# A change to a kernel

A Trainium2 kernel in raw Bass. Each change is traced through the code before it is run; then its result is given, and at the end why.

## The inputs

The reference program's inputs, by name, type and shape:

~~~text
L0_attn_x: float32 [4, 1024, 256]
L0_attn_Wq: float32 [256, 256]
L0_attn_Wk: float32 [256, 256]
L0_attn_Wv: float32 [256, 256]
L0_attn_Wg: float32 [256, 16]
L0_attn_bg: float32 [16]
L0_attn_Wo: float32 [256, 256]
L0_attn_bo: float32 [256]
L0_ffn_gate_w: float32 [8, 256]
L0_ffn_w_gate: float32 [8, 256, 176]
L0_ffn_w_up: float32 [8, 256, 176]
L0_ffn_w_down: float32 [8, 176, 256]
L0_ffn_shgate_w: float32 [256]
L0_ffn_shw_gate: float32 [256, 352]
L0_ffn_shw_up: float32 [256, 352]
L0_ffn_shw_down: float32 [352, 256]
~~~

## The kernel

This version passes the check below. Parts that the changes do not touch are left out, as marked.

~~~python
import concourse.bass as bass
from concourse import mybir
from collections import namedtuple
from contextlib import ExitStack
import numpy as np
F32 = mybir.dt.float32
F32R = mybir.dt.float32r
U32 = mybir.dt.uint32
I32 = mybir.dt.int32
ALU = mybir.AluOpType
ACT = mybir.ActivationFunctionType
AX = mybir.AxisListType
B, L, D = 4, 1024, 256
HEADS, DH = 16, 16
E, HE, HS = 8, 176, 352
P = 128
KD = D // P
GT = 4
GN = GT * P
NT = B * L // P
NG = NT // GT
# ... lines 22 to 29 left out
SLOTS = 2 * NT + E - 1
ROWS = B * L
ES = ROWS + P
RW = D + 4
# ... lines 34 to 36 left out
REST = HE - P
# ... lines 38 to 67 left out
    c[:, C_PAR] = (p // DH) % 2 == 0
    c[:, C_PAR + 1] = (p // DH) % 2 == 1
    c[:, C_TOK:C_TOK + NT + PADS] = 2 * (np.arange(NT + PADS)[None, :] * P + p[:, None])
    c[:, C_OWN:C_OWN + GT] = (p[:, None] // 32) == np.arange(GT)[None, :]
    c[:, C_ROW:C_ROW + E] = np.arange(E) * ES - 1
    for ao in range(2 * 2):
        c[:, C_PAIR + ao * 4:C_PAIR + ao * 4 + 4] = ((p[:, None] // 32) == np.arange(4)[None, :]) * ((p[:, None] // DH) % 2 == ao % 2)
    c[:, C_SEG:C_SEG + E * GT] = np.arange(E * GT)[None, :] % GT != 0
    for q in range(P):
        if q % 32 < HEADS:
            h = NATURAL[q % 32]
            c[q, C_EXP + h * DH:C_EXP + (h + 1) * DH] = 1.0
    return c
def bc(ap, axis, n):
    v = ap.unsqueeze(axis)
    s = list(v.shape)
    s[axis] = n
    return v.broadcast_to(s)
Use = namedtuple("Use", "bank n full")
Norm = namedtuple("Norm", "kind g f slot before xn used")
RINGS = {"feed": dict(T=(0, 1, 2), GU=(3, 4, 5), PY=(6, 7)),
         "experts": dict(T=(0, 1, 2, 3, 4), G=(5, 6, 7)),
         "attend": dict(T=(5, 6, 7), O=(4,), R=(4,), W=(0,), D=(1,))}
WHEN = dict(scores=0.0, mask=0.15, select=0.3, turn_copy=-0.55, back=1.25, attend=1.35, proj=-1.65, rope=-1.55, v_copy=-1.2,
            rope_sum=-1.3, turn=-0.6, values=0.5, ocopy=0.7, wo_turn=1.72, wo_copy=1.75, state=0.76, phi_exp=-1.1, state_sum=0.85, state_scale=0.9, state_wide=1.5,
            wo=1.95, phi=-0.8, wo_add=1.98, tile_stats=-8.1, tile_stats2=2.85, sum=-12.5, bias=-1.1,
            stats=-5.1, power=-5.05, scale=-4.7, xt=-4.15, xt_copy=-4.1, xt_low=-4.05, beta=-2.7, beta_tanh=-2.6, beta_decay=-2.5, decay=-1.9, decay_read=-1.85)
WHEN2 = dict(stats=5.9, power=5.95, scale=6.3, xt=6.75, xt_copy=6.8, xt_low=6.85, gap=0.05, rout=7.6, rout_copy=7.65, rturn=7.75, top=7.8, top_tanh=7.9, rank=8.75, place=8.95, scatter=9.9, every=1.0)
FEED = dict(split=-1.2, split_every=0.17, stats=-3.0, power=-2.95, scale=-2.6, half=0.1, xt=-2.0, xt_copy=-1.95, xt_low=-1.9, gap=0.15, rout=-1.5, rout_copy=-1.48, rturn=-1.45, top=-1.4, top_tanh=-1.3,
            rank=-1.0, place=-0.9, scatter=-0.8, every=0.2, unit=0.0, unit_every=0.155, table=0.2, ends=0.3, slots=0.6, blank=-1.6, fixed=1.0, low_dve=5.0)
# ... lines 98 to 106 stand in the diff
EARLY, LATE = (0, 1, 7, 2), (3, 4, 5, 6)
def getr(table, key):
    return table.setdefault(key, [])
class Plan:
    def __init__(self):
        self.steps, self.at, self.norms = [], {}, []
        self.uses, self.fulls = [0] * 8, [0] * 8
        self.turn = {}
# ... lines 115 to 127 stand in the diff
        self.fulls[b] += kind not in ("PY", "O")
        if kind in ("W", "D"):
            self.at["masked", key] = self.scored
    def add(self, name, *a):
        self.steps.append((name, a))
    def norm(self, kind, g, f, slot, last):
        ring = (0,) if kind == "A" else ((0, 1, 2), (1, 3))[f]
        turn = self.xn_turn.get((kind, f), 0)
        xn = ring[turn % len(ring)]
        self.xn_turn[kind, f] = turn + 1
        self.norms.append([kind, g, f, slot, self.slot_last.get(slot), xn, self.xn_last.get(xn)])
        self.xn_last[xn] = len(self.norms) - 1
        self.slot_last[slot] = last
        return len(self.norms) - 1
    def xt(self, r, k):
        self.take(("xt", r, k))
        self.add("xt", r, k)
        self.add("xt_copy", r, k)
        self.add("xt_low", r, k)
    def rout(self, r):
        self.take(("rout", r))
        self.add("rout", r)
        self.add("rout_copy", r)
        self.take(("rturn", r))
        self.add("rturn", r)
        self.add("top", r)
        self.add("top_tanh", r)
    def before(self, f, g):
        r = getr(self.rs, (f, g))
        slot = SLOT_OF[f][g] if f == 0 else ROUTE_SLOT
        return [lambda: (r.append(self.norm("F", g, f, slot, ("gu", f, g, 1, 2) if f == 0 else ("rout", len(self.norms)))), self.add("stats", r[0]), self.add("power", r[0])),
                lambda: self.add("scale", r[0], 0), lambda: self.add("scale", r[0], 1)]
    def route(self, f, g):
        r = getr(self.rs, (f, g))
        return ([lambda: self.xt(r[0], 0), lambda: self.xt(r[0], 1), lambda: self.rout(r[0]), lambda: self.add("weights", r[0]),
                 lambda: (self.take(("rank", r[0])), self.add("rank", r[0])), lambda: self.add("place", r[0])]
                + [lambda c=c: self.add("scatter", r[0], c) for c in range(GT)])
    def shared(self, f, g):
        return [lambda hf=hf, j=j: self.unit(f, g, hf, j) for hf in range(2) for j in range(3)]
    def unit(self, f, g, hf, j):
        m = self.units
        self.units += 1
        self.take(("gu", f, g, hf, j), "GU")
        self.add("gate_up", f, g, SLOT_OF[f][g], hf, j, m)
        self.unit_key.append(("gu", f, g, hf, j))
        self.low.append(self.low_on)
        if self.pending:
            self.add("hidden", self.pending[-1][4], self.pending[-1][3])
        if len(self.pending) == LAG:
            self.down()
        self.pending.append((f, g, hf, j, m))
    def down(self):
        f, g, hf, j, m = self.pending.pop(0)
        if j == 0:
            self.take(("py", f, g, hf), "PY")
        self.add("down", f, g, hf, j, m)
        if j == 2:
            self.add("shared_add", f, g, hf, m)
    def flush(self):
        if self.pending:
# ... lines 188 to 204 stand in the diff
            if 0 <= j - 2 < SLOTS:
                self.take(("y", f, j - 2))
                self.add("expert_down", f, j - 2)
            if j + 2 < SLOTS:
# ... lines 209 to 230 stand in the diff
            self.add("store", g)
    def sums(self, f, groups):
        for k, g in enumerate(groups):
            self.add("sum", f, g, 0)
            if k:
                self.add("sum", f, groups[k - 1], 1)
        self.add("sum", f, groups[-1], 1)
    def first(self):
        items, w = [], FEED
        def on(at, step):
            items.append((at, len(items), step))
        self.add("load", 0)
        self.add("load", 1)
        for k in range(NP):
            on(w["split"] + k * w["split_every"], lambda k=k: (self.add("split", k), self.add("load", k + 2) if k + 2 < NP else None))
        on(w["split"] + NP * w["split_every"], lambda: self.add("lows_store"))
        for g in range(NG):
            r = getr(self.rs, (0, g))
            on(g + w["stats"], lambda g=g, r=r: (r.append(self.norm("F", g, 0, SLOT_OF[0][g], ("gu", 0, g, 1, 2))), self.add("stats", r[0])))
            on(g + w["power"], lambda r=r: self.add("power", r[0]))
            for h in range(2):
                on(g + w["scale"] + h * w["half"], lambda r=r, h=h: self.add("scale", r[0], h))
            for k in range(KD):
                on(g + w["xt"] + k * w["gap"], lambda r=r, k=k: (self.take(("xt", r[0], k)), self.add("xt", r[0], k)))
                for name in ("xt_copy", "xt_low"):
                    on(g + w[name] + k * w["gap"], lambda r=r, k=k, name=name: self.add(name, r[0], k))
            on(g + w["rout"], lambda r=r: (self.take(("rout", r[0])), self.add("rout", r[0])))
            on(g + w["rout_copy"], lambda r=r: self.add("rout_copy", r[0]))
            on(g + w["rturn"], lambda r=r: (self.take(("rturn", r[0])), self.add("rturn", r[0])))
            for name in ("top", "top_tanh"):
                on(g + w[name], lambda r=r, name=name: self.add(name, r[0]))
            on(g + w["rank"], lambda r=r: (self.take(("rank", r[0])), self.add("rank", r[0])))
            on(g + w["place"], lambda r=r: self.add("place", r[0]))
            for c in range(GT):
                on(g + w["scatter"] + c * w["every"], lambda r=r, c=c: self.add("scatter", r[0], c))
        units = [s for g in range(NG) if g not in RAMP for s in self.shared(0, g)]
        for k, unit in enumerate(units):
            on(w["unit"] + k * w["unit_every"], unit)
        last = NG - 1 + w["table"]
        on(w["blank"], lambda: self.add("blank"))
        for f in range(2):
            on(w["fixed"] + f, lambda f=f: self.add("fixed", f))
        on(last, lambda: (self.take(("count", 0)), self.add("count", 0)))
        on(last + w["ends"], lambda: self.add("ends", 0))
        on(last + w["slots"], lambda: self.add("slots", 0))
        for at, _, step in sorted(items, key=lambda x: x[:2]):
# ... lines 277 to 283 stand in the diff
            def step():
                if before is not None:
                    before()
                self.add(name, *[a[0] if isinstance(a, list) else a for a in args])
            items.append((at + WHEN[name], len(items), step))
        def take(key, kind="T"):
            return lambda: self.take((key[0], *[a[0] if isinstance(a, list) else a for a in key[1:]]), kind)
        def on(at, step):
            items.append((at, len(items), step))
        self.add("attend_start")
        self.add("halve")
        self.sums(0, (0, 1))
        for g in range(2, NG):
            put("sum", 4 * g, 0, g, 0)
            put("sum", 4 * g + 2, 0, g, 1)
        for n in range(NT):
            g, c = n // GT, n % GT
            put("tile_stats", n, 0, g, c)
            put("proj", n, n, before=lambda n=n: (self.take(("qk", n)), self.take(("v", n))))
            for name in ("rope", "v_copy", "rope_sum", "phi_exp", "phi", "turn_copy", "mask", "select", "ocopy", "attend", "wo_copy", "wo_add"):
                put(name, n, n)
            put("turn", n, n, before=take(("turn", n)))
            put("scores", n, n, before=lambda n=n: self.score(n))
            put("values", n, n, before=take(("o", n), "O"))
            put("back", n, n, before=take(("back", n), "R"))
            put("wo_turn", n, n, before=take(("wo_turn", n), "W"))
            put("wo", n, n, before=take(("wo", n)))
            if n < NT - B:
                put("state", n, n, before=take(("ds", n), "D"))
                put("state_sum", n, n)
# ... lines 314 to 340 left out
                    on(n + w[name] + k * w["gap"], lambda r=r, k=k, name=name: self.add(name, r[0], k))
            on(n + w["xt_low"] + w["gap"], lambda r=r, g=g: self.add("xt_store", r[0], g))
            on(n + w["rout"], lambda r=r: (self.take(("rout", r[0])), self.add("rout", r[0])))
            on(n + w["rout_copy"], lambda r=r: self.add("rout_copy", r[0]))
            on(n + w["rturn"], lambda r=r: (self.take(("rturn", r[0])), self.add("rturn", r[0])))
            for name in ("top", "top_tanh"):
                on(n + w[name], lambda r=r, name=name: self.add(name, r[0]))
            on(n + w["rank"], lambda r=r: (self.take(("rank", r[0])), self.add("rank", r[0])))
            on(n + w["place"], lambda r=r: self.add("place", r[0]))
            for c in range(GT):
                on(n + w["scatter"] + c * w["every"], lambda r=r, c=c: self.add("scatter", r[0], c))
        for n, g in ((NT - 2, 0), (NT, 1), (NT + 1, 2), (NT + 1, 3)):
            on(n, lambda g=g: self.add("xt_load", g))
        self.low_on = "dve"
        for k, unit in enumerate(fill):
            on(UNITS["fill"] + k * UNITS["fill_every"], unit)
        on(UNITS["fill"] + len(fill) * UNITS["fill_every"], self.flush)
        on(UNITS["fill"] + len(fill) * UNITS["fill_every"], lambda: self.enter("attend"))
        units = [s for g in EARLY for s in self.shared(1, g)]
        on(UNITS["after"], lambda: self.enter("feed"))
        for k, unit in enumerate(units[:AFTER_UNITS]):
            on(UNITS["after"] + k * UNITS["after_every"], unit)
        for _, _, step in sorted(items, key=lambda x: x[:2]):
            step()
        units = units[AFTER_UNITS:]
        self.take(("count", 1))
        self.add("count", 1)
        for s in units[:1]:
            s()
        self.add("ends", 1)
# ... lines 371 to 377 stand in the diff
    def score(self, n):
        self.at["scores", n] = tuple(self.uses[:4])
        self.scored = n + 1
    def enter(self, phase):
        self.phase = phase
def mix(first, second, between):
    n, m = len(first), len(second)
    done = 0
    for k, s in enumerate(first):
        s()
        while done * n < (k + 1) * m and done < m:
            second[done]()
            done += 1
        between()
NP = 2 + E // 2 + E // 2 + KD
def run(plan, parts):
    for name, a in plan.steps:
        if name in parts:
            parts[name](*a)
def build(nc, x_d, wq_d, wk_d, wv_d, wg_d, bg_d, wo_d, bo_d, gw_d, eg_d, eu_d, ed_d, sgw_d, sg_d, su_d, sd_d, c_d, rows_d, y_d, xt_d, lows_d, out_d):
    plan = Plan()
    at, units, norms = plan.at, plan.unit_key, [Norm(*n) for n in plan.norms]
    ctx = ExitStack()
    with ctx:
        def sb(name, shape, dt=F32):
            return ctx.enter_context(nc.sbuf_tensor(name, shape, dt))
        def sem(name):
            return ctx.enter_context(nc.semaphore(name))
        X = sb("X", [P, NT, D])
        CN = sb("CN", [P, C_ALL])
        SGU = [sb(f"SGU{k}", [P, 2, KD, HS], F32R) for k in "hl"]
        SD = [sb(f"SD{k}", [P, 3, D], F32R) for k in "hl"]
        EGU = [sb(f"EGU{k}", [P, E, KD, 2 * HE], F32R) for k in "hl"]
# ... lines 411 to 435 left out
        EJ = sb("EJ", [P, SLOTS + 1])
        YIDX = sb("YIDX", [P, 8], U32)
        EID = sb("EID", [1, SLOTS + 1], I32)
        SRC = sb("SRC", [1, SLOTS + 1], I32)
        NEI = sb("NEI", [1, E], I32)
        SLOTW, ZN = 2 * KD * GN, 10 * KD * GN
        ZH = ZN + 3 * GT * RW
        ZT = ZH + 2 * GT * D
        SIZE = ZT + 1536 + 480
        with nc.sbuf_tensor("MEMR", [P, SIZE], F32R) as MEMR:
            pass
        MEM = sb("MEM", [P, SIZE])
        def zone(a, b):
            top = [a]
            def part(n, dt=F32):
                x = top[0]
                top[0] += n
                assert top[0] <= b, (top, b)
                return MEM[:, x:x + n] if dt == F32 else MEMR[:, x:x + n]
            return part
        part = zone(0, ZN)
        LOWS = EGU[1][:, E - AWAY:E, :, :].rearrange("p e k n -> p (e k n)")
        SLOT = [MEMR[:, k * SLOTW:(k + 1) * SLOTW] for k in range(5)] + [LOWS[:, 0:SLOTW]]
        XT = [[m[:, k * KD * GN:(k + 1) * KD * GN].rearrange("p (k n) -> p k n", k=KD) for k in range(2)] for m in SLOT]
        part = zone(ZN, ZH)
        XN = [part(GT * RW).rearrange("p (c d) -> p c d", c=GT) for _ in range(3)]
        part = zone(ZH, ZT)
        HH = [part(HALF, F32R) for _ in range(3)]
        HL = [part(HALF, F32R) for _ in range(3)]
        TH = [part(HALF) for _ in range(2)]
        part = zone(3 * SLOTW, ZN)
        STG = [part(1408) for _ in range(2)]
        part = zone(ZT, ZT + 1536)
        CMPE = part((SLOTS + 1) * E).rearrange("p (j e) -> p j e", e=E)
        TILES, CUM, LEAP = (part(E) for _ in range(3))
        SRCF = part(SLOTS + 1)[0:1, :]
        FILL = sb("FILL", [P, RW + PADS - 1])[:, :]
        part = zone(ZT + 1536, SIZE)
        HOT = part(2 * GT * E).rearrange("p (k t e) -> p k t e", k=2, e=E)
        TMP = part(2 * GT * E).rearrange("p (k t e) -> p k t e", k=2, e=E)
# ... lines 476 to 486 stand in the diff
        QK = [part(2 * D) for _ in range(2)]
        VF = [part(HEADS * VW + VP - VW) for _ in range(3)]
        VA = [f[:, 0:HEADS * VW].rearrange("p (h d) -> p h d", d=VW) for f in VF]
        XN.append(part(GT * RW).rearrange("p (c d) -> p c d", c=GT))
        part = zone(ZT, ZT + 1536)
        QT = [part(2 * P).rearrange("p (a t) -> p a t", a=2) for _ in range(2)]
        OT = part(4 * P)
        BT, DP = part(P), part(P)
        EN = part(GT)
        IDEC = [part(GT * HEADS).rearrange("p (c h) -> p c h", c=GT) for _ in range(2)]
        PT = [part(2 * GT).rearrange("p (a c) -> p a c", a=2) for _ in range(3)]
        DN, RD = part(HEADS), part(HEADS)
        part = zone(ZH - GT * RW, ZH)
        KM = [part(4 * P).rearrange("p (a o t) -> p a o t", a=2, o=2) for _ in range(2)]
        part = zone(SLOTW, 2 * SLOTW)
        AMS = part(16 * P).rearrange("p (b i t) -> p b i t", b=4, i=4)
        part = zone(ZH, ZT)
        U = [part(4 * VW).rearrange("p (a n) -> p a n", a=2) for _ in range(B)]
        UW = [part(HEADS * VW).rearrange("p (i b d) -> p i b d", i=4, b=4) for _ in range(B)]
        Y = part(D).rearrange("p (h d) -> p h d", d=DH)
        YT = part(D).rearrange("p (k t) -> p k t", k=KD)
        PSA = ctx.enter_context(nc.psum_tensor("PSA", [P, 8 * 512], F32))
        PS = [PSA[:, k * 512:(k + 1) * 512] for k in range(8)]
        SCORES = PSA[:, 0:4 * 512].rearrange("p (b i t) -> p b i t", b=4, i=4)
        ident = CN[:, C_ID:C_ID + P]
        causal = CN[:, C_CAUSAL:C_CAUSAL + P]
        ones = CN[:, C_ONES:C_ONES + P]
        iota = CN[:, C_IOTA:C_IOTA + P]
        tok = CN[:, C_TOK:C_TOK + NT + PADS]
        rope = CN[:, C_ROPE:C_ROPE + CB * 16].rearrange("p (t c) -> p t c", c=16)
# ... lines 517 to 527 left out
        s_xts, s_xtl = [[sem(f"xt{g}_{k}") for g in range(NG)] for k in ("kept", "loaded")]
        s_zero, s_blank, s_fill, s_yidx = sem("filler_cleared"), sem("filler_ready"), sem("fillers_stored"), sem("result_rows")
        s_gap, s_e2, s_hot = sem("gap"), sem("top2_tanh"), sem("members")
        s_th, s_hh, s_hl, s_hv, s_dn = sem("gate_tanh"), sem("hidden_high"), sem("hidden_low"), sem("hidden_low_vector"), sem("down_done")
# ... lines 532 to 552 left out
        def ready(eng, key):
            u = at[key]
            eng.wait_ge(s_full[u.bank], u.full + 1)
            return PS[u.bank]
# ... lines 557 to 575 left out
        for e in range(0, E, 2):
# ... lines 577 to 580 left out
            pieces.append((ld, [(P, 0, 4 * 2 * HE, EGU, 3 + e)]))
        for e in range(0, E, 2):
            ld = [(P, 0, 2 * D, 2, ed_d[e:e + 2, 0:P, :].rearrange("e p d -> p e d")),
                  (REST, 2 * D, 4 * D, 2, ed_d[e:e + 2, P:HE, :].rearrange("e p d -> p e d"))]
# ... lines 585 to 606 left out
        splits = [len(c) for _, c in pieces]
        staged = [0, 0]
        arrive = []
        for k, (ld, _) in enumerate(pieces):
# ... lines 611 to 619 left out
        def stored(r, k):
            return 128 * sum(n.kind == "F" and n.xn == k for n in norms[:r])
        first_unit = min(i for i, k in enumerate(units) if k[1] == 1)
        def f_end(f):
            return 1 + max(i for i, n in enumerate(norms) if n.kind == "F" and n.f == f)
        norm_a = {n.g: i for i, n in enumerate(norms) if n.kind == "A"}
        def routed(r):
            return sum(n.kind == "F" for n in norms[:r])
        def lows(engine, m):
            return plan.low[:m].count(engine)
        def low_done(eng, m):
            eng.wait_ge(s_hl if plan.low[m] == "pool" else s_hv, lows(plan.low[m], m) + 1)
        def y_stores(f, k):
            per = len(range(k, SLOTS, 3))
            return 16 * per * (f + 1)
        @block.sync
        def _(sp):
            sp.dma_start(X[:, 0:GT, :], x_view[:, 0]).then_inc(s_x[0], 16)
            sp.dma_start(CN[:, 0:C_FIRST], c_d[:, 0:C_FIRST]).then_inc(s_const, 16)
            def load(k):
# ... lines 640 to 642 left out
                for item in pieces[k][0]:
                    if len(item) == 4:
                        e, kd, w, m = item
                        dst = stage[:, 0:8 * HE].rearrange("p (e k w n) -> p e k w n", e=2, k=KD, w=2)[:, :, kd, w, :]
                        src = m[e:e + 2, kd * P:(kd + 1) * P, :].rearrange("e p h -> p e h")
                    else:
                        rows, a, b, t, src = item
                        dst = stage[0:rows, a:b]
                        if t:
                            dst = dst.rearrange("p (t n) -> p t n", t=t)
                    sp.dma_start(dst, src).then_inc(s_stage[k % 2], 16)
                g = k + 1
                if g < NG:
                    sp.dma_start(X[:, g * GT:(g + 1) * GT, :], x_view[:, g]).then_inc(s_x[g], 16)
                if k == 1:
                    sp.dma_start(CN[:, C_FIRST:C_ALL], c_d[:, C_FIRST:C_ALL]).then_inc(s_tables, 16)
                if k == NP - 1:
                    sp.wait_ge(s_prep, 1)
                    sp.dma_start(G32[:, :, 0:HEADS], wg_d.rearrange("(k p) n -> p k n", p=P)).then_inc(s_gate, 16)
                    for c in range(GT):
                        sp.dma_start(HBG[32 * c:32 * c + HEADS, :], bg_d.rearrange("(p a) -> p a", a=1)).then_inc(s_gate, 16)
                    sp.dma_start(WO[:, :, :], wo_d.rearrange("(k p) n -> p k n", p=P)).then_inc(s_wo, 16)
            def fixed(f):
                sp.wait_ge(s_blank, 1)
                for w in range(E - 1):
                    sp.dma_start(rows_d[f][E * ES + w * P:E * ES + (w + 1) * P, :], FILL[:, E + w:E + w + RW]).then_inc(s_fill, 16)
            def ends(f):
                sp.wait_ge(s_ends, f + 1)
                ends = [sp.value_load(NEI[0:1, e:e + 1], min_val=e * ES, max_val=e * ES + ROWS) for e in range(E)]
                for e, end in enumerate(ends):
                    sp.dma_start(rows_d[f][bass.ds(end, P), :], FILL[:, e:e + RW]).then_inc(s_fill, 16)
            def fetch(f, j):
                if j == 0:
                    sp.wait_ge(s_slots, f + 1)
# ... lines 677 to 683 stand in the diff
                    taken(sp, ("xg", f, j - 4))
                    sp.wait_ge(s_yidx, f * SLOTS + j - 3)
                row = sp.value_load(SRC[0:1, j:j + 1], min_val=0, max_val=E * ES + (E - 2) * P)
                sp.dma_start(XG[j % 4], rows_d[f][bass.ds(row, P), :]).then_inc(s_fetch[j % 4], 16)
            def xt_store(r, g):
                if g == NG - 1:
                    return
                for k in range(KD):
                    taken(sp, ("xt", r, k))
                sp.dma_start(xt_d[g], SLOT[ROUTE_SLOT].bitcast(F32)).then_inc(s_xts[g], 16)
            def xt_load(g):
                slot = SLOT_OF[1][g]
                sp.wait_ge(s_xts[g], 16)
                if g == 0:
                    ready(sp, ("v", NT - GT - 1))
                elif g == 1:
                    ready(sp, ("v", NT - 1))
                elif g == 2:
                    sp.wait_ge(s_av, NT)
                elif g == 3:
                    ready(sp, ("turn", NT - 1))
                elif g == 4:
# ... lines 706 to 712 stand in the diff
                    sp.wait_ge(s_wlo[k % 2], low_by(k))
                sp.dma_start(lows_d, LOWS.bitcast(F32)).then_inc(s_lows, 16)
            def lows_load():
                ready(sp, ("gu", 1, NG - 1, 1, 2))
                sp.wait_ge(s_lows, 16)
                sp.dma_start(LOWS.bitcast(F32), lows_d).then_inc(s_lows, 16)
            def store(g):
                sp.wait_ge(s_sum[g], 64)
                if g in LATE:
                    sp.wait_ge(s_out, LATE.index(g) + 1)
                sp.dma_start(o_view[:, g], X[:, g * GT:(g + 1) * GT, :]).then_inc(s_store, 16)
            run(plan, {"load": load, "fixed": fixed, "ends": ends, "fetch": fetch, "store": store, "xt_store": xt_store, "xt_load": xt_load, "lows_store": lows_store, "lows_load": lows_load})
            sp.wait_ge(s_store, 16 * NG)
        @block.gpsimd
        def _(pool):
            pool.wait_ge(s_prep, 1)
            with nc.allow_non_contiguous_dma("router columns"):
                for k in range(KD):
                    pool.dma_start(R32[:, k, 0:E], gw_d[:, k * P:(k + 1) * P].rearrange("e p -> p e")).then_inc(s_small, 16)
                    pool.dma_start(R32[:, k, E:E + 1], sgw_d[k * P:(k + 1) * P].rearrange("(p a) -> p a", a=1)).then_inc(s_small, 16)
            nc.gpsimd.memset(ER[:, :, :].bitcast(F32), 0.0).then_inc(s_clear, 1)
            pool.wait_ge(s_const, 16)
            def split(k):
                stage = STG[k % 2]
                for i, (rows, a, b, W, which) in enumerate(pieces[k][1]):
                    if low_engine(k, i) != "pool":
                        continue
                    hi, lo = targets(W, which)
                    pool.wait_ge(s_whi, high_by(k) + i + 1)
# ... lines 742 to 754 left out
                    for y in range(3):
                        pool.wait_ge(s_ys[y], y_stores(f, y))
                    if f == 0 or g in EARLY:
                        for hf in range(2):
                            taken(pool, ("py", f, g, hf))
                else:
                    pool.wait_ge(s_sum[g], 32 * f + 16)
                pool.dma_start(X[:, g * GT:(g + 1) * GT, :], y_view[f][:, g * GT:(g + 1) * GT, k, :], accum_op=ALU.add).then_inc(s_sum[g], 16)
            def scatter(r, c):
                n = norms[r]
                if c == 0:
                    pool.wait_ge(s_xn, r + 1)
                    pool.wait_ge(s_wt, routed(r) + 1)
                    pool.wait_ge(s_pos, routed(r) + 1)
                i = n.g * GT + c
                for k in range(2):
                    pool.indirect_dma_start(out=rows_d[n.f], out_offset=bass.IndirectOffsetOnAxis(ap=POSU[:, k, i:i + 1], axis=0),
                                            in_=XN[n.xn][:, c, :], in_offset=None).then_inc(s_xst[n.xn], 16)
            def blank():
                nc.gpsimd.memset(FILL, 0.0).then_inc(s_zero, 1)
                pool.wait_ge(s_tables, 16)
                pool.wait_ge(s_zero, 1)
                nc.gpsimd.tensor_copy(FILL[:, D + 1:D + 1 + PADS], tok[:, NT:NT + PADS]).then_inc(s_blank, 1)
            def hidden(m, j):
                h = HJ[j]
                if plan.low[m] != "pool":
                    return
                pool.wait_ge(s_hh, m + 1)
                if m >= 3:
                    pool.wait_ge(s_dn, m - 2)
# ... lines 785 to 791 stand in the diff
                        h = nc.gpsimd.memset(H[k][:, :], 0.0)
                    h.then_inc(s_pads, 1)
                    pool.wait_ge(s_slots, f + 1)
                pool.wait_ge(s_fetch[j % 4], 16 * (f * len(range(j % 4, SLOTS, 4)) + j // 4 + 1))
                x = XG[j % 4]
                nc.gpsimd.tensor_scalar(YIDX[:, j % 8:j % 8 + 1], x[:, D:D + 1], EJ[:, j:j + 1], x[:, D + 1:D + 2], ALU.is_equal, ALU.add).then_inc(s_yidx, 1)
            def expert_down(f, j):
                taken(pool, ("y", f, j))
                pool.wait_ge(s_yidx, f * SLOTS + j + 1)
                pool.indirect_dma_start(out=y_d[f], out_offset=bass.IndirectOffsetOnAxis(ap=YIDX[:, j % 8:j % 8 + 1], axis=0),
                                        in_=YS[j % 3], in_offset=None).then_inc(s_ys[j % 3], 16)
            def attend_start():
                for k in range(3):
                    pool.wait_ge(s_ys[k], y_stores(0, k))
                for k in range(3):
                    last = nc.gpsimd.memset(VF[k], 1.0)
                last.then_inc(s_start, 1)
            def rope_sum(n):
                taken(pool, ("qk", n))
                nc.gpsimd.tensor_tensor(RC, RC, RT, ALU.add).then_inc(s_ro, 1)
            def phi(n):
                pool.wait_ge(s_ex, n + 1)
                if n >= 2:
                    ready(pool, ("ds" if n - 2 < NT - B else "turn", n - 2))
                nc.gpsimd.tensor_tensor(QK[n % 2], RC, RT, ALU.add).then_inc(s_qk, 1)
            def state_scale(n):
                g = n // B
                u = U[n % B]
                taken(pool, ("ds", n))
                taken(pool, ("decay", g))
                nc.gpsimd.tensor_tensor(u, u, bc(PT[g % 3][:, :, n % B], 2, 2 * VW), ALU.mult).then_inc(s_u, 1)
            def state_wide(n):
                pool.wait_ge(s_u, n + 1)
                if n >= B:
                    ready(pool, ("back", n))
# ... lines 827 to 831 left out
            run(plan, {"split": split, "power": power, "bias": bias, "sum": sum, "scatter": scatter, "blank": blank, "hidden": hidden, "expert_x": expert_x, "expert_down": expert_down, "attend_start": attend_start,
                       "rope_sum": rope_sum, "phi": phi, "state_scale": state_scale, "state_wide": state_wide, "select": select})
        @block.scalar
        def _(act):
# ... lines 836 to 842 left out
            def scale(r, half):
                n = norms[r]
                if half == 0:
                    act.wait_ge(s_rstd, r + 1)
                    if n.used is not None:
                        ready(act, ("xt", n.used, KD - 1))
# ... lines 849 to 853 left out
            def xt_copy(r, k):
                n = norms[r]
                t = ready(act, ("xt", r, k))
                if k == 0 and n.before is not None:
                    ready(act, n.before)
# ... lines 859 to 861 left out
                if k == 0 and n.kind == "F" and n.f == 1:
                    if n.g == 0:
                        act.wait_ge(s_lows, 16)
                        ready(act, ("y", 0, SLOTS - 1))
# ... lines 866 to 868 left out
            def rout_copy(r):
                t = ready(act, ("rout", r))
                if routed(r) > 0:
                    ready(act, ("rturn", [i for i in range(r) if norms[i].kind == "F"][-1]))
                a(LT[:, :], t[:, 0:P], ACT.Copy).then_inc(free(("rout", r)), 1)
            def top_tanh(r):
# ... lines 875 to 879 left out
                if n.kind == "F" and n.f == 0 and n.g == 0:
# ... lines 881 to 888 left out
            def gate_up(f, g, slot, hf, j, m):
                h = HJ[j]
                t = ready(act, ("gu", f, g, hf, j))
                if f == 1 and m == first_unit:
                    ready(act, ("wo", NT - 1))
# ... lines 894 to 896 left out
            def hidden(m, j):
                h = HJ[j]
                taken(act, units[m])
                if m >= 3:
                    act.wait_ge(s_dn, m - 2)
                a(HH[m % 3][0:h, :], TH[m % 2][0:h, :], ACT.Copy).then_inc(s_hh, 1)
            def expert_x(f, j):
                t = ready(act, ("xg", f, j))
                if j >= 2:
                    ready(act, ("g", f, j - 2))
                a(XGR[j % 2][0][:, :, :], t[:, 0:D].rearrange("p (k t) -> p k t", k=KD), ACT.Copy).then_inc(s_xgh, 1)
            def expert_up(f, j):
                t = ready(act, ("g", f, j))
                if j >= 2:
                    taken(act, ("g", f, j - 2))
                a(TE[j % 2], t[:, 0:HE], ACT.Silu).then_inc(s_te, 1)
            def expert_turn(f, j):
                t = ready(act, ("ht", f, j))
                if j >= 2:
                    ready(act, ("y", f, j - 2))
                a(HTR[j % 2][0][:, :, :], t[:, 0:D].rearrange("p (k t) -> p k t", k=2), ACT.Copy).then_inc(s_hth, 1)
            def expert_down(f, j):
                t = ready(act, ("y", f, j))
                q = len(range(j % 3, j, 3)) + f * len(range(j % 3, SLOTS, 3))
# ... lines 921 to 923 left out
            def beta_tanh(g):
                t = ready(act, ("beta", g))
# ... lines 926 to 938 left out
            def turn_copy(n):
                t = ready(act, ("turn", n))[:, :].rearrange("p (a b t) -> p a b t", a=2, b=2)
                if n >= 2:
                    ready(act, ("back", n - 2))
# ... lines 943 to 945 left out
                last.then_inc(free(("turn", n)), 1)
# ... lines 947 to 951 left out
            def ocopy(n):
                act.wait_ge(s_av, n + 1)
                if n >= 1:
                    ready(act, ("back", n - 1))
                a(OT, PS[at["o", n].bank][:, :], ACT.Copy).then_inc(free(("o", n)), 1)
            def wo_copy(n):
                t = ready(act, ("wo_turn", n))
                if n >= 1:
                    ready(act, ("wo", n - 1))
                a(YT, t[:, 0:D].rearrange("p (k t) -> p k t", k=KD), ACT.Copy).then_inc(free(("wo_turn", n)), 1)
            run(plan, {"split": split, "scale": scale, "xt_copy": xt_copy, "top_tanh": top_tanh, "rout_copy": rout_copy, "gate_up": gate_up, "hidden": hidden, "mask": mask, "ocopy": ocopy, "expert_x": expert_x, "expert_up": expert_up,
# ... lines 963 to 965 left out
        def _(dve):
# ... lines 967 to 980 left out
            def stats(r):
                n = norms[r]
                settle()
                if n.kind == "F" and n.f == 0:
# ... lines 985 to 988 left out
                for c in range(GT):
                    v.bn_aggr(MV[:, c, :], (STA if n.kind == "A" else ST)[:, c, :])
# ... lines 991 to 1006 left out
            def top(r):
                n = norms[r]
                q = n.f * NG + n.g
                t = ready(dve, ("rturn", r))[:, 0:P].rearrange("p (c e) -> p c e", c=GT)
# ... lines 1011 to 1035 left out
            def gate_up(f, g, slot, hf, j, m):
                h = HJ[j]
                t = PS[at["gu", f, g, hf, j].bank]
                dve.wait_ge(s_th, m + 1)
                v.tensor_tensor(TH[m % 2][0:h, :], t[0:h, HALF:2 * HALF], TH[m % 2][0:h, :], ALU.mult).then_inc(free(("gu", f, g, hf, j)), 1)
            def hidden(m, j):
                if plan.low[m] != "dve":
# ... lines 1043 to 1045 left out
                if m >= 3:
                    dve.wait_ge(s_dn, m - 2)
                v.tensor_tensor(HL[m % 3][0:h, :], TH[m % 2][0:h, :], HH[m % 3][0:h, :].bitcast(F32), ALU.subtract).then_inc(s_hv, 1)
            def shared_add(f, g, hf, m):
                i = g * GT + 2 * hf
                dve.wait_ge(s_dn, m + 1)
                dve.wait_ge(s_wt, f * NG + g + 1)
                if f == 1 and g in LATE:
# ... lines 1054 to 1059 left out
            def place(r):
                n = norms[r]
                tiles = slice(n.g * GT, (n.g + 1) * GT)
                t = ready(dve, ("rank", r))
# ... lines 1064 to 1070 left out
            def ends(f):
                t = ready(dve, ("count", f))
                v.scalar_tensor_tensor(NEI[:, :], t[0:1, 0:E], 1.0, CN[0:1, C_ROW:C_ROW + E], ALU.add, ALU.add).then_inc(s_ends, 1)
                v.tensor_scalar(TILES, t[:, 0:E], 63.5, 1.0 / P, ALU.add, ALU.mult).then_inc(free(("count", f)), 1)
            def slots(f):
# ... lines 1076 to 1081 left out
                v.tensor_tensor(CMPE, bc(iota[:, 0:SLOTS + 1], 2, E), bc(CUM, 1, SLOTS + 1), ALU.is_ge)
# ... lines 1083 to 1086 left out
                v.tensor_tensor(CMPE[0:1], CMPE[0:1], bc(LEAP[0:1], 1, SLOTS + 1), ALU.mult)
# ... lines 1088 to 1091 left out
                v.scalar_tensor_tensor(SRC[:, :], iota[0:1, 0:SLOTS + 1], float(P), SRCF, ALU.mult, ALU.add).then_inc(s_slots, 1)
            def expert_x(f, j):
                x, w = XG[j % 4], WY[:, j % 8:j % 8 + 1]
                dve.wait_ge(s_fetch[j % 4], 16 * (f * len(range(j % 4, SLOTS, 4)) + j // 4 + 1))
# ... lines 1096 to 1098 left out
                dve.wait_ge(s_xgh, f * SLOTS + j + 1)
# ... lines 1100 to 1102 left out
            def expert_up(f, j):
                t = PS[at["g", f, j].bank]
                dve.wait_ge(s_te, f * SLOTS + j + 1)
                if j == 0:
                    dve.wait_ge(s_pads, f + 1)
                if j >= 2:
                    ready(dve, ("ht", f, j - 2))
                h = H[j % 2]
                v.tensor_tensor(h[:, 0:P], t[:, HE:HE + P], TE[j % 2][:, 0:P], ALU.mult)
                v.tensor_tensor(h[:, P:2 * P].rearrange("p (a n) -> p a n", a=2)[:, :, 0:REST], bc(t[:, HE + P:2 * HE], 1, 2),
                                bc(TE[j % 2][:, P:HE], 1, 2), ALU.mult).then_inc(free(("g", f, j)), 1)
            def expert_turn(f, j):
                dve.wait_ge(s_hth, f * SLOTS + j + 1)
# ... lines 1116 to 1133 left out
            def decay_read(g):
                t = ready(dve, ("decay", g))
# ... lines 1136 to 1139 left out
            def turned(n):
                t = ready(dve, ("qk", n))[:, :].rearrange("p (h a d) -> p h a d", a=2, d=8)
# ... lines 1142 to 1153 left out
            def v_copy(n):
                g, c = n // GT, n % GT
                idec = IDEC[g % 2][:, c, :]
                t = ready(dve, ("v", n))
# ... lines 1158 to 1171 left out
            def state_sum(n):
                t = ready(dve, ("ds", n))[:, 0:4 * VW].rearrange("p (a n) -> p a n", a=2)
# ... lines 1174 to 1179 left out
            def attend(n):
                g, c = n // GT, n % GT
                if n >= 1:
                    ready(dve, ("wo_turn", n - 1))
                o = ready(dve, ("back", n))[:, :].rearrange("p (h d) -> p h d", d=VP)
# ... lines 1185 to 1189 left out
            def wo_add(n):
                t = ready(dve, ("wo", n))
                dve.wait_ge(s_boa[n // GT], 16)
                v.tensor_tensor(X[:, n, :], t[:, 0:D], X[:, n, :], ALU.add).then_inc(free(("wo", n)), 1)
            run(plan, {"split": split, "stats": stats, "xt_low": xt_low, "top": top, "gate_up": gate_up, "hidden": hidden,
# ... lines 1195 to 1198 left out
        def _(pe):
# ... lines 1200 to 1227 left out
            def gate_up(f, g, slot, hf, j, m):
                h = HJ[j]
                key = ("gu", f, g, hf, j)
# ... lines 1231 to 1233 left out
                if hf == 0 and j == 0:
                    if f == 1 and g < NG - 1:
                        pe.wait_ge(s_xtl[g], 16)
                    else:
                        for k in range(KD):
                            taken(pe, ("xt", plan.rs[f, g][0], k))
# ... lines 1240 to 1247 left out
            def down(f, g, hf, j, m):
                h = HJ[j]
                t = PS[at["py", f, g, hf].bank]
                if j == 0:
                    fresh(pe, ("py", f, g, hf))
                if f == 0 and g == 0 and hf == 0 and j == 0:
                    split_done(1)
                low_done(pe, m)
                for c in range(2):
                    for i, (a, b) in enumerate(PASSES):
                        last = mm(t[:, c * D:(c + 1) * D], (HH, HL)[a][m % 3][0:h, c * P:(c + 1) * P], SD[b][0:h, j, :],
                                  start=j == 0 and i == 0 and c == 0, stop=j == 2 and i == 2, skip_group_check=True)
                last.then_inc(s_dn, 1)
# ... lines 1261 to 1273 left out
            def expert_x(f, j):
                t = fresh(pe, ("xg", f, j))
                pe.wait_ge(s_fetch[j % 4], 16 * (f * len(range(j % 4, SLOTS, 4)) + j // 4 + 1))
# ... lines 1277 to 1280 left out
            def expert_up(f, j):
# ... lines 1282 to 1292 left out
                for k in range(KD):
                    for a, b in PASSES:
                        last = mm(t[:, 0:2 * HE], XGR[j % 2][a][:, k, :], EGU[b][:, bass.ds(e, 1), k, :], start=i == 0, stop=i == 3 * KD - 1)
                        i += 1
                last.then_inc(full(("g", f, j)), 1)
            def expert_turn(f, j):
                t = fresh(pe, ("ht", f, j))
                taken(pe, ("g", f, j))
                for k in range(2):
                    last = nc.tensor.transpose(t[:, k * P:(k + 1) * P], H[j % 2][:, k * P:(k + 1) * P], ident)
# ... lines 1303 to 1349 left out
            def turn(n):
                t = fresh(pe, ("turn", n))
# ... lines 1352 to 1354 left out
                last.then_inc(full(("turn", n)), 1)
            def scores(n):
                taken(pe, ("turn", n))
# ... lines 1358 to 1418 left out
            run(plan, {"xt": xt, "rout": rout, "rturn": rturn, "gate_up": gate_up, "down": down, "rank": rank, "count": count, "expert_x": expert_x,
                       "expert_up": expert_up, "expert_turn": expert_turn, "expert_down": expert_down, "beta": beta, "decay": decay,
                       "proj": proj, "turn": turn, "scores": scores, "state": state, "values": values, "back": back, "wo_turn": wo_turn, "wo": wo})
# ... lines 1422 to 1434 left out
def kernel(**inputs):
# ... lines 1436 to 1439 left out
    for name in _INS:
        a = np.ascontiguousarray(arranged(name, inputs[name]))
        arrays[f"in_{name}"] = a
        args.append(nc.dram_tensor(f"in_{name}", a.shape, mybir.dt.from_np(a.dtype), kind="ExternalInput").ap())
    c = constants()
    arrays["in_constants"] = c
    args.append(nc.dram_tensor("in_constants", c.shape, F32, kind="ExternalInput").ap())
# ... lines 1447 to 1449 left out
    args.append(nc.dram_tensor("lows_away", (P, AWAY * KD * 2 * HE), F32).ap())
    args.append(nc.dram_tensor("out", (B, L, D), F32, kind="ExternalOutput").ap())
# ... lines 1452 to 1454 left out
~~~

## The check

Each version is built for the chip and then run in the instruction-level simulator with its race detector on. The run must end, and the outputs must be finite and agree with the reference within bounds. A version can fail by a data race, a semaphore race, a deadlock, NaN or inf, wrong values, a read of memory that it has not written, or a refusal by the build. The simulator fills memory that was never written with NaN and refuses most reads of bytes that still belong to an earlier tile.

## Change 1, to the kernel above

~~~diff
--- before.py
+++ after.py
@@ -98,9 +98,12 @@
 RAMP = (6, 7)
 UNITS = dict(fill=-9.5, fill_every=0.6, after=33.5, after_every=0.35)
 AFTER_UNITS = 14
+OVER = 2
+HOLD = 1
 LAG = 3
-SLOT_OF = ((0, 1, 2, 0, 4, 3, 1, 2), (0, 2, 1, 3, 4, 2, 0, 5))
+SLOT_OF = ((0, 1, 2, 0, 4, 3, 1, 2), (0, 2, 1, 3, 4, 2, 1, 5))
 ROUTE_SLOT = 5
+SLOT_OF_ZERO = (3, 0)
 MB = 2
 AWAY = 3
 A_SLOT = (0, 2)
@@ -115,13 +118,14 @@
         self.phase = "feed"
         self.slot_last = {}
         self.scored = 0
-        self.units, self.units_by, self.low, self.low_on = 0, {}, [], "pool"
+        self.units, self.low, self.low_on = 0, [], "pool"
         self.pending, self.unit_key, self.rs, self.xn_turn, self.xn_last = [], [], {}, {}, {}
         self.stage()
     def take(self, key, kind="T"):
-        ring = RINGS[self.phase][kind]
-        k = self.turn.get((self.phase, kind), 0)
-        self.turn[self.phase, kind] = k + 1
+        ring = RINGS["feed" if kind in ("GU", "PY") else self.phase][kind]
+        phase = "feed" if kind in ("GU", "PY") else self.phase
+        k = self.turn.get((phase, kind), 0)
+        self.turn[phase, kind] = k + 1
         b = ring[k % len(ring)]
         self.at[key] = Use(b, self.uses[b], self.fulls[b])
         self.uses[b] += 1
@@ -188,17 +192,23 @@
             self.add("hidden", self.pending[-1][4], self.pending[-1][3])
         while self.pending:
             self.down()
-    def experts(self, f):
+    def experts(self, f, over):
         self.phase = "experts"
-        self.units_by[f] = self.units
+        self.turn["experts", "G"] = 0
         for j in range(4):
             self.add("fetch", f, j)
+        if self.pending:
+            self.add("hidden", self.pending[-1][4], self.pending[-1][3])
+        while len(self.pending) > HOLD:
+            self.down()
         self.xg(f, 0)
         self.xg(f, 1)
         for j in range(SLOTS + 3):
             if j < SLOTS:
                 self.take(("g", f, j), "G")
                 self.add("expert_up", f, j)
+            while self.pending and j < SLOTS:
+                self.down()
             if 0 <= j - 1 < SLOTS:
                 self.take(("ht", f, j - 1))
                 self.add("expert_turn", f, j - 1)
@@ -209,22 +219,24 @@
                 self.xg(f, j + 2)
             if j + 4 < SLOTS:
                 self.add("fetch", f, j + 4)
+            if j >= SLOTS and over:
+                over.pop(0)()
+        self.phase = "feed"
     def xg(self, f, j):
         self.take(("xg", f, j))
         self.add("expert_x", f, j)
     def stage(self):
         self.first()
-        self.experts(0)
-        self.phase = "feed"
-        self.attention([s for g in RAMP for s in self.shared(0, g)])
-        self.experts(1)
-        self.phase = "feed"
-        rest = [s for g in LATE for s in self.shared(1, g)]
+        ramp = [s for g in RAMP for s in self.shared(0, g)]
+        self.experts(0, ramp[:OVER])
+        self.attention(ramp[OVER:])
+        late = [s for g in LATE for s in self.shared(1, g)]
+        self.low_on = "dve"
+        self.experts(1, late[:OVER])
         self.sums(1, LATE + EARLY)
         for g in EARLY:
             self.add("store", g)
-        self.low_on = "dve"
-        for s in rest:
+        for s in late[OVER:]:
             s()
         self.flush()
         for g in LATE:
@@ -277,7 +289,6 @@
             self.low_on = "dve" if at > w["low_dve"] else "pool"
             step()
         self.low_on = "dve"
-        self.flush()
     def attention(self, fill):
         items = []
         def put(name, at, *args, before=None):
@@ -371,7 +382,6 @@
         self.add("slots", 1)
         for s in units[1:]:
             s()
-        self.flush()
         for g in (6, 5, 4):
             self.add("xt_load", g)
         self.add("lows_load")
@@ -476,11 +486,12 @@
         MXE, PB = part(GT * E), part(GT * E).rearrange("p (t e) -> p t e", e=E)
         MX = MXE.rearrange("p (e t) -> p t e", t=GT)
         RUN = part((NT + 1) * E).rearrange("p (t e) -> p t e", e=E)
-        part = zone(ZN, SIZE)
+        part = zone(0, SLOTW)
         XG = [part(RW) for _ in range(4)]
+        H = [part(2 * P) for _ in range(2)]
+        TE = [part(HE) for _ in range(2)]
+        part = zone(ZN, ZH)
         YS = [part(D) for _ in range(3)]
-        TE = [part(HE) for _ in range(2)]
-        H = [part(2 * P) for _ in range(2)]
         XGR, HTR = ([[part(D, F32R).rearrange("p (k t) -> p k t", k=2) for _ in range(2)] for _ in range(2)] for _ in range(2))
         part = zone(3 * SLOTW, ZN)
         RC, RT = part(2 * D), part(2 * D)
@@ -677,7 +688,7 @@
                     sp.wait_ge(s_fill, 16 * (2 * (E - 1) + E * (f + 1)))
                     for k in range(3 + f):
                         sp.wait_ge(s_xst[k], stored(f_end(f), k))
-                    sp.wait_ge(s_dn, plan.units_by[f])
+                    ready(sp, ("gu", f, SLOT_OF_ZERO[f], 1, 2))
                     for k in range(KD):
                         taken(sp, ("xt", f_end(f) - 1, k))
                 if j >= 4:
@@ -706,7 +717,7 @@
                     sp.wait_ge(s_av, NT)
                     sp.wait_ge(s_xst[3], stored(f_end(1), 3))
                 else:
-                    ready(sp, ("gu", 1, {5: 1, 6: 0}[g], 1, 2))
+                    ready(sp, ("gu", 1, {5: 1, 6: 2}[g], 1, 2))
                 sp.dma_start(SLOT[slot].bitcast(F32), xt_d[g]).then_inc(s_xtl[g], 16)
             def lows_store():
                 for k in (E // 2, 1 + E // 2):
@@ -785,7 +796,7 @@
                 nc.gpsimd.tensor_tensor(HL[m % 3][0:h, :], TH[m % 2][0:h, :], HH[m % 3][0:h, :].bitcast(F32), ALU.subtract).then_inc(s_hl, 1)
             def expert_x(f, j):
                 if j == 0:
-                    pool.wait_ge(s_dn, plan.units_by[f])
+                    ready(pool, ("gu", f, SLOT_OF_ZERO[f], 1, 2))
                     for k in range(3 + f):
                         pool.wait_ge(s_xst[k], stored(f_end(f), k))
                     for k in range(2):
~~~

### Trace

1. The hunks in order.
- Constants: `OVER`, `HOLD` and `SLOT_OF_ZERO` are new; `SLOT_OF[1][6]` goes from 0 to 1.
- Plan: `units_by` goes. `take` always draws GU and PY from the feed rings (3,4,5) and (6,7).
- `experts(f, over)`: G turn reset to 0, downs drained to one, the last down after the first `expert_up`, and two `over` units in the tail.
- `stage`: two ramp or late units pass to `experts`; `low_on` is set earlier.
- Two `flush` calls go, in `first` and before `xt_load` 6.
- Memory: XG, H and TE move to slot 0; YS, XGR and HTR to (ZN, ZH).
- `fetch` and pool `expert_x`: the `s_dn` wait becomes `ready` on a gate-up. `xt_load(6)` waits on g=2.

2. Space. SLOTW = 2·2·512 = 2048 floats. XG takes 4·260 = 1040, H 512 and TE 352, in all 1904: fits. ZH−ZN = 3·4·260 = 3120. YS takes 768 and XGR plus HTR 8·256 = 2048, in all 2816: fits. SIZE does not change. The expert buffers no longer reach ZH, where HH, HL and TH live, so a shared unit may be open beside the experts.

3. Does anything live in slot 0 when `fetch(f,0)` writes XG? For f=0, `SLOT_OF[0]` = (0,1,2,0,4,3,1,2): the last holder is g=3, and `SLOT_OF_ZERO[0]` is 3. Its key ("gu",0,3,1,2) exists, since RAMP is (6,7). For f=1, slot 0 belongs to g=0 only. The attention tiles alternate over `A_SLOT` (0,2); group 6 is the last in slot 0, and `xt_load(0)` waits for `("v", NT - GT - 1)`. The gate-ups of g=0 wait for `s_xtl[0]`. `ready(sp, ("gu", f, SLOT_OF_ZERO[f], 1, 2))` therefore follows every reader and writer. The pool memset of H has the same wait.

4. TE is written by ScalarE after `ready(act, ("g", f, 0))`. The Trainium skill's TensorE page says matmuls start and complete in program order, so the g=3 (or g=0) gate-up has ended by then. H is written by VectorE after `s_pads`. Closed.

5. Who still reads (ZN, ZH) when YS, XGR and HTR are first written? XN[0..2] lie there. Their scatters are covered by `s_xst[k]` in `fetch`, their transposes by `taken(sp, ("xt", f_end(f) - 1, k))` and PE order. The first XGR write waits for the xg transpose, which waits for `s_fetch[0]`, whose DMA was issued after those waits. HTR and YS come later still. KM in the last third is read by score matmuls, before these on PE. Closed.

6. The reverse side: can the first attention norm overwrite buffers of experts(0)? XN[0] covers ZN to ZN+1040, now the three YS and 272 floats of XGR. `scale` waits `s_rstd`. `power` runs on the pool queue, behind `attend_start`, which waits `y_stores(0, k)` for all three rings. So the YS reads by DMA have landed. XGR's reads precede the y(70) matmuls, which ScalarE met in its own `expert_down`. The body of `power` is left out, but `scale` follows `s_rstd` and `power` is a pool part.

7. `xt_copy` of that norm, with the `xt_low` behind it, writes slot 0, over XG, H and TE. Its `n.before` is ("gu",0,3,1,2), which says nothing of the experts. Is there another order? It waits for the PE transpose, which follows every `expert_x`, `expert_turn` and `expert_down` on PE, so XG and H reads on PE are over. VectorE's reads of TE feed H. The pool's reads of XG make YIDX, which the y scatters need (`s_yidx`), and those scatters were awaited before `power`. VectorE's read of the weight column feeds WY, used for the y copies; those lines are left out, but its XGR low half, later in the same step, is needed by PE. The order holds.

8. Unit pipeline. After `first`, 36 units have been issued and three are pending: j = 0, 1, 2 of one half. `experts` adds `hidden` for the last, then two downs (the first takes PY), leaving j=2. Then g(0) takes bank 5, `expert_up` is added, then the last down and `shared_add`. Could G land on the open PY bank? G turn is reset, so g(0) is bank 5, and g(1), bank 6, is added after `shared_add`. Without the reset SLOTS = 71 would leave turn 71 % 3 = 2, bank 7; the reset covers f=1. The pending set there is again j=0,1,2 of g=2, since 24 units end on a whole half.

9. Tail. For j = 71, 72, 73, `over` pops at j=71 and 72; two items, no pop on an empty list (`and over`). The unit at 71 adds no `hidden`, as pending is empty; the one at 72 adds `hidden` of the first. The next unit, in `attention` or `late[OVER:]`, adds `hidden` of the second. No unit is skipped or doubled. `len(self.pending) == LAG` is met again at three. HH reuse waits `s_dn >= m - 2`, and downs stay in unit order.

10. Could the tail units deadlock on banks? GU turn 36 gives banks 3 and 4, shared with T of the experts. The release of each earlier use sits earlier in the step list on ACT or DVE, and every engine runs the same list. No wait points forward. Closed.

11. Tail unit data. For f=0, g=6 reads slot 1, untouched by the experts. For f=1, g=3 reads slot 3 after `s_xtl[3]`. Slots of LATE are 3, 4, 2, 1: none is slot 0, which explains the move of g=6. `xt_load(6)` into slot 1 waits for ("gu",1,2,1,2), the last holder of slot 1; that gate-up is in PE's list before and needs no later sync-queue work, since `xt_load(2)` was issued earlier. AMS also sits in slot 1, but g=2 was loaded after `s_av` reached NT.

12. In `attention` the fill has 10 units, so flush and `enter("attend")` come at −3.5 instead of −2.3. The xt step of group 0 for k=1 at −3.15 and its beta step at −2.7 fall between, both moving from ring (0,1,2) to (5,6,7). Their copies follow at −3.1 and −2.6, and the rotation shifts by two on a ring all T users share. GU never runs during scores: the fill ends before 0 and the next units begin at 33.5. The flush precedes U and UW, as state work for n=0 comes later.

13. `sum` for EARLY groups waits `taken(pool, ("py", 1, 2, 1))`, whose `shared_add` is now after `expert_up(1,0)`, ahead of the sums in the list. `shared_add` for LATE follows the sums in the list, as the tail units trigger no down. `low_on` is dve in both tails, so the pool `hidden` returns and `low_done` uses `s_hv`.

14. Weighing. No fault was found in slots, banks, counts or order. The riskiest new access is the first attention `xt_copy` and `xt_low` into slot 0 over XG, H and TE; PE order and `pool.wait_ge(s_ys[k], y_stores(0, k))` ahead of `power` close it. What remains is the unprinted wait lines in `scale`, `stats` and `xt_low`. The forecast is a pass; the leading alternative is a data race at the experts-to-attention hand-over.

Verdict before the run: it passes the check (chance of passing: 80 in 100).

### Result

The version passed the check.

## Why change 1 passed

A near version deadlocked:

~~~text
DeadlockException: Deadlock detected!
simulate(): machine quiescent with 6 timeline(s) still parked — deadlock:
  Core 0: DVE waits for ACT, ACT waits for PE, PE waits for DVE.
  Core 0: DVE is stuck at I-11446 (EventSemaphore, just before kernel.py:1121): expert_tanh (Sem184) is 71 and must be >= 72. ACT I-7347 (Activation, kernel.py:922) would add 1, but ACT is stuck at it; 70 more instructions would add to it.
  Core 0: ACT is stuck at I-7347 (Activation, kernel.py:922): bank7_full (Sem107) is 87 and must be >= 88. PE I-21889 (Matmult, kernel.py:1305) would add 1, but comes 10 instructions after I-21867, where PE is stuck; 23 more instructions would add to it.
[cut]
~~~

From that version to this one:

~~~diff
--- before.py
+++ after.py
@@ -195,4 +195,5 @@
     def experts(self, f, over):
         self.phase = "experts"
+        self.turn["experts", "G"] = 0
         for j in range(4):
             self.add("fetch", f, j)
~~~

The easiest place to break was the PSUM bank of the first expert product while a shared-expert sum is still open. With `HOLD = 1`, one j=2 `down` is added only after `expert_up` of j=0. Its `shared_add`, which frees the PY bank, is later still.

Entering `experts(1)`, 36 + 12 + 24 = 72 units have been issued, making 24 halves. The last half took PY turn 23, so bank 7 of (6, 7) is open.

The first expert phase takes G 71 times. Without `self.turn["experts", "G"] = 0`, the next index is 71 % 3 = 2, also bank 7. The near version's run fits this. DVE wants `expert_tanh` at 72, which is f=1, j=0, and ACT wants `bank7_full` at 88 from the expert matmul. PE is parked 10 instructions before that matmul. It is likely waiting in the unprinted `fresh` for DVE's release of bank 7, though the printed part of the message says only that PE waits for DVE and does not name the semaphore. The release needs `shared_add`, behind `expert_up` on DVE, and also the held `down`, behind `expert_up` on PE.

The reset gives g(0) bank 5 in both phases. Bank 6 follows only after the held `down` and `shared_add`. The rule comes from the plan's code: a bank's release must not lie, on any engine it depends on, behind the bank's next user or behind a step that waits for that user.

The trace in hindsight. Step 8 decided it: it recounted three pending units, G turn 71 % 3 = 2 giving bank 7, and bank 5 after the reset. It did not work out that the open PY bank at f=1 is 7 (turn 23), nor name the deadlock that would follow. Step 14 ranked the hand-over race as riskiest instead.

Steps 6 and 7 rest on left-out bodies of `power`, `scale` and the VectorE part of `expert_x`. Step 12 rests on left-out plan lines. For this simulated run the pass settles the hand-over doubt of step 14; chip behaviour is not run.

To carry over. When an accumulation is held open across a phase change, compute its bank and the first banks of the next phase's rings for every entry, including rings whose turn carries over, and check that the release is listed before the bank's next user.
